# A change to a kernel

A Trainium2 kernel in raw Bass. Each change is traced through the code before it is run; then its result is given, and at the end why.

## The inputs

The reference program's inputs, by name, type and shape:

~~~text
x: float32 [6250, 256]
src: int32 [200000]
dst: int32 [200000]
L0_gnn_W: float32 [3, 256, 256]
L0_gnn_b: float32 [3, 256]
L0_gnn_gamma: float32 [3, 256]
L0_gnn_beta: float32 [3, 256]
L0_ffn_ln_w: float32 [256]
L0_ffn_ln_b: float32 [256]
L0_ffn_W: float32 [256, 256]
L0_ffn_b: float32 [256]
~~~

## The kernel

This version passes the check below. Parts that the changes do not touch are left out, as marked.

~~~python
# ... lines 1 to 6 stand in the diff
F16 = mybir.dt.float16
I32 = mybir.dt.int32
ALU = mybir.AluOpType
ACT = mybir.ActivationFunctionType
AX = mybir.AxisListType
EPS = 1e-5
# ... lines 13 to 15 left out
TS = 7
WIN = 10
WC = 3
RING = 4
F16_TOP = 2.0 ** 14
def pipeline(eng, slots, depth, unroll, stage):
# ... lines 22 to 30 left out
def build_gnn_ffn(nc, x, src, dst, gnn_w, gnn_b, gnn_gamma, gnn_beta, ffn_ln_w, ffn_ln_b, ffn_w, ffn_b, out):
    N, D = x.shape
    E = src.shape[0]
    L = gnn_w.shape[0]
    KC = D // P
    T = -(-N // P)
    LAST = N - (T - 1) * P
# ... lines 38 to 42 left out
    G = T // TS
# ... lines 44 to 49 left out
    KEYS = WIN * T
    root = ExitStack()
    with root:
        def sem(name):
            return root.enter_context(nc.semaphore(name))
        def sb(stack, name, shape, dt=F32):
            return stack.enter_context(nc.sbuf_tensor(name, shape, dt))
        def ps(stack, name, shape, dt=F32):
            return stack.enter_context(nc.psum_tensor(name, shape, dt))
        def dram(name, shape, dt):
            return nc.dram_tensor(name, shape, dt, kind="Internal").ap()
        def row(buf, t):
            return buf[:, bass.ds(t, 1), :].rearrange("p a d -> p (a d)")
        state = sb(root, "state", [P, T, D])
        mv = sb(root, "mv", [P, T, 2])
        rstd = sb(root, "rstd", [P, T])
        neg_half = sb(root, "neg_half", [P, T])
        eps_tile = sb(root, "eps_tile", [P, TS])
        ident = sb(root, "ident", [P, P])
# ... lines 69 to 76 left out
        count_tab = dram("count_tab", [T, P, T * P], F16)
        range_tab = dram("range_tab", [T, 2], F32)
        h_tab = dram("h_tab", [T * P, D], F32)
        gnn = root.enter_context(ExitStack())
        dinv = sb(gnn, "dinv", [P, T])
        degs = sb(gnn, "degs", [P, T])
        scale_up = sb(gnn, "scale_up", [P, L, T])
        scale_down = sb(gnn, "scale_down", [P, L, T])
# ... lines 85 to 87 left out
        iota_part = sb(gnn, "iota_part", [P, 1])
        ident_h = sb(gnn, "ident_h", [P, P], F16)
        ones_h = sb(gnn, "ones_h", [P, 1], F16)
        half_tile = sb(gnn, "half_tile", [P, 2, L])
# ... lines 92 to 97 stand in the diff
        part_done, key_done, minmax_done, tabs_stored = sem("part_done"), sem("key_done"), sem("minmax_done"), sem("tabs_stored")
        stat_done, base_made = sem("stat_done"), sem("base_made")
        thr_loaded, most_loaded, find, idx_made, rows_got, start_stored, start_loaded = (
            sem(s) for s in ("thr_loaded", "most_loaded", "find", "idx_made", "rows_got", "start_stored", "start_loaded"))
        bound, bound_pe, bound_pool = sem("bound"), sem("bound_pe"), sem("bound_pool")
        starts = sb(gnn, "starts", [1, W_ALL], I32)
        with ExitStack() as ph:
# ... lines 105 to 114 left out
            with nc.Block() as block:
# ... lines 116 to 146 left out
                def _(act):
                    for i in range(L):
                        act.dma_start(w_gnn[:, i, :, :],
                                      gnn_w[i, :, :].rearrange("(k p) d -> p k d", p=P)).then_inc(params_loaded, 16)
# ... lines 151 to 157 stand in the diff
                    g.iota(w_base[:, :], [[WIN, WPT]], base=0, channel_multiplier=P,
                           allow_small_or_imprecise_dtypes=True).then_inc(base_made, 1)
                    g.iota(iota_row[:, :], [[1, P]], base=0, channel_multiplier=0, allow_small_or_imprecise_dtypes=True)
                    g.iota(iota_h[:, :], [[1, KEYS]], base=0, channel_multiplier=0, allow_small_or_imprecise_dtypes=True)
# ... lines 162 to 169 left out
                    g.affine_select(out=ident[:, :], in_=ident[:, :], compare_op=ALU.not_equal, fill=1.0,
                                    base=0, pattern=[[-1, P]], channel_multiplier=1).then_inc(const_set, 1)
# ... lines 172 to 224 left out
                def _(pool):
                    pool.wait_ge(idx_made, 1)
                    for g in range(WG):
                        nc.gpsimd.indirect_dma_start(got[:, g, :], None, dst_tab[:, :],
                                                     bass.IndirectOffsetOnAxis(idx[:, g:g + 1], 0)).then_inc(rows_got, 16)
                    pool.wait_ge(bound, 3 * L + 2)
                    nc.gpsimd.tensor_tensor(norm[:, :, :], norm[:, :, :], half_tile[:, :, :], ALU.pow).then_inc(bound_pool, 1)
                @block.tensor
                def _(pe):
                    pe.wait_ge(bound, L)
                    nc.tensor.matmul(wsum_ps[:, :], ones_f[:, :], wsum[:, :], start=True, stop=True).then_inc(bound_pe, 1)
# ... lines 236 to 304 left out
                def is_tile(t):
                    return not isinstance(t, int) or 0 <= t < T
                def late(t, n):
                    return not isinstance(t, int) or t >= n
# ... lines 309 to 400 left out
                def _(dve):
                    nc.vector.tensor_reduce(part_sum[:, :], degs[:, :], AX.X, ALU.add).then_inc(total_made, 1)
                    dve.wait_ge(total_done, 1)
                    nc.vector.tensor_scalar(flag[:, :], total_ps[0:1, :], float(E), None, ALU.is_equal).then_inc(flag_made, 1)
                @block.tensor
                def _(pe):
                    pe.wait_ge(total_made, 1)
                    nc.tensor.matmul(total_ps[:, :], ones_f[:, :], part_sum[:, :], start=True, stop=True).then_inc(total_done, 1)
        def counted(eng):
            return eng.value_load(flag[0:1, 0:1], min_val=0, max_val=1)
        h_stack = gnn.enter_context(ExitStack())
        h_split = sb(h_stack, "h_split", [P, T, 2 * D], F16)
        strips = sb(h_stack, "strips", [P, RING, T * P], F16)
# ... lines 414 to 517 left out
                def _(pool):
                    with pool.If(counted(pool) == 0):
                        nc.gpsimd.iota(kup, [[1, CH]], base=1, channel_multiplier=0,
                                       allow_small_or_imprecise_dtypes=True)
                        nc.gpsimd.iota(kdown, [[-1, CH]], base=CH, channel_multiplier=0,
                                       allow_small_or_imprecise_dtypes=True).then_inc(kdown_set, 1)
# ... lines 524 to 552 left out
        with nc.Block() as block:
            @block.vector
            def _(dve):
                nc.vector.tensor_scalar(degs[:, :], degs[:, :], 1.0, None, ALU.add).then_inc(deg1_made, 1)
                dve.wait_ge(dinv_made, 1)
                for i in range(L):
                    nc.vector.tensor_scalar(scale_up[:, i, :], dinv[:, :], sigma[:, i, 0:1], None, ALU.mult)
                    nc.vector.tensor_scalar(scale_down[:, i, :], dinv[:, :], sigma[:, i, 1:2], None, ALU.mult)
            @block.gpsimd
# ... lines 562 to 589 stand in the diff
            v.tensor_scalar(xr, row(state, t), mv[:, tt, 0:1].rearrange("p a c -> p (a c)"), rstd[:, tt],
                            ALU.subtract, ALU.mult).then_inc(dch, 1)
            if i > 0:
                dve.wait_ge(dch, base + 1)
                v.tensor_tensor(xr, xr, rows3[:, i - 1, 1, :], ALU.mult).then_inc(dch, 1)
                dve.wait_ge(dch, base + 2)
# ... lines 596 to 604 stand in the diff
            bd = 0 if i == 0 else T + (i - 1) * T * per
            with ExitStack() as ph:
                xr = sb(ph, f"{nm}_xr", [P, 2, D])
                xt = sb(ph, f"{nm}_xt", [P, 2, KC, P])
                xt_ps = ps(ph, f"{nm}_xt_ps", [P, 2, 512])
                h_ps = ps(ph, f"{nm}_h_ps", [P, 2, 512])
                with nc.Block() as block:
                    def is_tile(t):
                        return not isinstance(t, int) or 0 <= t < T
                    def late(t, n):
# ... lines 615 to 689 stand in the diff
                def steps(eng, body, tail=None):
                    with eng.Fori(0, T) as t:
                        s0 = entry(eng, t, 0, 0, T * CH)
                        n = entry(eng, t, 1, 1, CH)
                        k0 = entry(eng, t, 2, 0, CH - 1)
                        with eng.Fori(0, n) as j:
                            body(t, s0 + j, k0 + j)
                        if tail:
                            tail(t)
# ... lines 699 to 766 stand in the diff
                            dve.wait_ge(whole_made, T)
                            dve.wait_ge(h_stored, 16 * T)
                            dve.sem_inc(free, 1)
# ... lines 770 to 789 left out
                    def _(pool):
                        with pool.If(counted(pool) == 0):
                            pool.wait_ge(h_stored, 16 * T)
                            def body(t, s, k):
                                kk = nc.s_assert_within(k, 0, CH - 1)
                                pool.wait_ge(free, s + 1)
                                nc.gpsimd.tensor_copy(idx[:, :], src_col[:, bass.ds(kk, 1)]).then_inc(idx_ready, 1)
                                pool.wait_ge(idx_ready, s + 1)
                                pool.sem_inc(idx_seen, 1)
                                nc.gpsimd.indirect_dma_start(rows[:, :], None, h_tab[:, :],
# ... lines 800 to 844 stand in the diff
        fw_sum = sem("fw_sum")
        with ExitStack() as ph:
            w_nat = sb(ph, "w_nat", [P, KC, D])
# ... lines 848 to 859 left out
                def _(sp):
                    sp.dma_start(w_nat[:, :, :], ffn_w.rearrange("(k p) c -> p k c", p=P)).then_inc(fw_loaded, 16)
                    sp.dma_start(fb[:, :], ffn_b.partition_broadcast(P)).then_inc(fw_loaded, 16)
                    with nc.allow_non_contiguous_dma(reason="two vectors onto partitions"):
                        sp.dma_start(lnw[:, :], ffn_ln_w.rearrange("(k p) -> p k", p=P)).then_inc(fw_loaded, 16)
                        sp.dma_start(lnb[:, :], ffn_ln_b.rearrange("(k p) -> p k", p=P)).then_inc(fw_loaded, 16)
# ... lines 866 to 896 left out
        SLOTS = 4
        BANKS = -(-TS // 2)
        Z_LAG, TURN_LAG, VAR_LAG, PE_LAG, H_LAG = 0, 4, 3, 1, 5
# ... lines 900 to 903 left out
        with ExitStack() as ph:
            h2 = sb(ph, "h2", [P, SLOTS, TS, D])
# ... lines 906 to 918 left out
            def late(s, n):
                return not isinstance(s, int) or s >= n
            with nc.Block() as block:
                @block.scalar
                def _(act):
                    def turn_out(s, u, j):
# ... lines 925 to 928 left out
                        nc.scalar.activation(zt[:, u, 4 * j:4 * j + 2 * tiles(j), :].rearrange("p a b -> p (a b)"),
                                             zt_ps[j][:, 0:n], ACT.Copy).then_inc(zt_copied, 1)
                    def stage(k, u):
                        if on(k):
                            if late(k, G):
                                act.wait_ge(h_done, (k - G + 1) * BANKS)
# ... lines 935 to 941 stand in the diff
                                turn_out(s, (u - TURN_LAG) % 2, j)
                        s = k - 2
                        if on(s):
                            act.wait_ge(h2_done, s + 1)
# ... lines 946 to 956 left out
                def _(dve):
                    v = nc.vector
                    def stage(k, u):
                        s = k - 1
                        if on(s):
# ... lines 962 to 968 stand in the diff
                            for j in range(BANKS):
                                dve.wait_ge(prod_done, s * BANKS + j + 1)
# ... lines 971 to 977 stand in the diff
                        s = k - VAR_LAG
                        if on(s):
                            dve.wait_ge(z_done, s + 1)
                            for i in range(TS):
                                last = v.bn_stats(zst[:, i, :], z[:, (u - VAR_LAG) % SLOTS, i, :])
# ... lines 983 to 1009 left out
                def _(pe):
# ... lines 1011 to 1018 left out
                    def multiply(s, u, j):
# ... lines 1020 to 1022 left out
                        for a in range(tiles(j)):
                            for c in range(KC):
                                last = nc.tensor.matmul(h_ps[j][:, a * D:(a + 1) * D], zt[:, u, 4 * j + 2 * a + c, :],
                                                        w_scan[:, c, :], start=c == 0, stop=c == KC - 1)
                        last.then_inc(prod_done, 1)
                    def stage(k, u):
# ... lines 1029 to 1036 left out
        out_made = sem("out_made")
        out_stored = sem("out_stored")
        with nc.Block() as block:
            @block.vector
# ... lines 1041 to 1055 stand in the diff
def kernel(**inputs):
    import numpy as _np
    import concourse.bacc as _bacc
# ... lines 1059 to 1071 left out
~~~

## The check

Each version is built for the chip and then run in the instruction-level simulator with its race detector on. The run must end, and the outputs must be finite and agree with the reference within bounds. A version can fail by a data race, a semaphore race, a deadlock, NaN or inf, wrong values, a read of memory that it has not written, or a refusal by the build. The simulator fills memory that was never written with NaN and refuses most reads of bytes that still belong to an earlier tile.

## Change 1, to the kernel above

~~~diff
--- before.py
+++ after.py
@@ -1,6 +1,6 @@
 import concourse.bass as bass
 from concourse import mybir
-from contextlib import ExitStack
+from contextlib import ExitStack, nullcontext
 P = 128
 F32 = mybir.dt.float32
 BF16 = mybir.dt.bfloat16
@@ -92,6 +92,7 @@
         ones_f = sb(gnn, "ones_f", [P, P])
         stats6 = sb(gnn, "stats6", [P, T, 6])
         w_gnn = sb(gnn, "w_gnn", [P, L, KC, D])
+        cols2 = sb(gnn, "cols2", [P, L, 2, KC])
         rows3 = sb(gnn, "rows3", [P, L, 3, D])
         x_loaded, edges_loaded, params_loaded = sem("x_loaded"), sem("edges_loaded"), sem("params_loaded")
         pad_set, const_set = sem("pad_set"), sem("const_set")
@@ -151,7 +152,11 @@
                         for j, v in enumerate((gnn_b, gnn_gamma, gnn_beta)):
                             act.dma_start(rows3[:, i, j, :],
                                           v[i:i + 1, :].partition_broadcast(P)).then_inc(params_loaded, 16)
-                    act.wait_ge(params_loaded, 16 * 4 * L)
+                        with nc.allow_non_contiguous_dma(reason="two vectors onto partitions"):
+                            for j, v in enumerate((gnn_gamma, gnn_beta)):
+                                act.dma_start(cols2[:, i, j, :],
+                                              v[i, :].rearrange("(k p) -> p k", p=P)).then_inc(params_loaded, 16)
+                    act.wait_ge(params_loaded, 16 * 6 * L)
                 @block.gpsimd
                 def _(pool):
                     g = nc.gpsimd
@@ -562,28 +567,32 @@
             def _(pool):
                 pool.wait_ge(deg1_made, 1)
                 nc.gpsimd.tensor_tensor(dinv[:, :], degs[:, :], neg_half[:, :], ALU.pow).then_inc(dinv_made, 1)
-        stat_steps, rstd_ready = sem("stat_steps"), sem("rstd_ready")
-        def rstd_of_rows(name, turn):
-            small, base = stat_steps, 7 * turn
+        stat_steps, stat_steps_only, rstd_ready = sem("stat_steps"), sem("stat_steps_only"), sem("rstd_ready")
+        def only(eng, always):
+            return nullcontext() if always else eng.If(counted(eng) == 0)
+        def rstd_of_rows(name, turn, always=True):
+            small, base = stat_steps if always else stat_steps_only, 7 * turn
             with ExitStack() as ph:
                 half = sb(ph, f"{name}_half", [P, T])
                 with nc.Block() as block:
                     @block.vector
                     def _(dve):
-                        v = nc.vector
-                        v.tensor_tensor(mv[:, :, 0], stats6[:, :, 1], stats6[:, :, 4], ALU.add).then_inc(small, 1)
-                        v.tensor_tensor(half[:, :], stats6[:, :, 1], stats6[:, :, 4], ALU.subtract).then_inc(small, 1)
-                        v.tensor_tensor(mv[:, :, 1], stats6[:, :, 2], stats6[:, :, 5], ALU.add).then_inc(small, 1)
-                        dve.wait_ge(small, base + 3)
-                        v.tensor_scalar(mv[:, :, 0], mv[:, :, 0], 0.5, None, ALU.mult).then_inc(small, 1)
-                        v.scalar_tensor_tensor(half[:, :], half[:, :], 0.25, half[:, :], ALU.mult, ALU.mult).then_inc(small, 1)
-                        v.tensor_scalar(mv[:, :, 1], mv[:, :, 1], 1.0 / D, EPS, ALU.mult, ALU.add).then_inc(small, 1)
-                        dve.wait_ge(small, base + 6)
-                        v.tensor_tensor(mv[:, :, 1], mv[:, :, 1], half[:, :], ALU.add).then_inc(small, 1)
+                        with only(dve, always):
+                            v = nc.vector
+                            v.tensor_tensor(mv[:, :, 0], stats6[:, :, 1], stats6[:, :, 4], ALU.add).then_inc(small, 1)
+                            v.tensor_tensor(half[:, :], stats6[:, :, 1], stats6[:, :, 4], ALU.subtract).then_inc(small, 1)
+                            v.tensor_tensor(mv[:, :, 1], stats6[:, :, 2], stats6[:, :, 5], ALU.add).then_inc(small, 1)
+                            dve.wait_ge(small, base + 3)
+                            v.tensor_scalar(mv[:, :, 0], mv[:, :, 0], 0.5, None, ALU.mult).then_inc(small, 1)
+                            v.scalar_tensor_tensor(half[:, :], half[:, :], 0.25, half[:, :], ALU.mult, ALU.mult).then_inc(small, 1)
+                            v.tensor_scalar(mv[:, :, 1], mv[:, :, 1], 1.0 / D, EPS, ALU.mult, ALU.add).then_inc(small, 1)
+                            dve.wait_ge(small, base + 6)
+                            v.tensor_tensor(mv[:, :, 1], mv[:, :, 1], half[:, :], ALU.add).then_inc(small, 1)
                     @block.gpsimd
                     def _(pool):
-                        pool.wait_ge(small, base + 7)
-                        nc.gpsimd.tensor_tensor(rstd[:, :], mv[:, :, 1], neg_half[:, :], ALU.pow).then_inc(rstd_ready, 1)
+                        with only(pool, always):
+                            pool.wait_ge(small, base + 7)
+                            nc.gpsimd.tensor_tensor(rstd[:, :], mv[:, :, 1], neg_half[:, :], ALU.pow).then_inc(rstd_ready, 1)
         def layer_input(dve, i, t, xr, dch, base):
             v = nc.vector
             tt = bass.ds(t, 1)
@@ -596,9 +605,10 @@
                 v.tensor_tensor(xr, xr, rows3[:, i - 1, 2, :], ALU.add).then_inc(dch, 1)
                 dve.wait_ge(dch, base + 3)
                 v.tensor_scalar(xr, xr, 0.0, None, ALU.max).then_inc(dch, 1)
+        xr_made, y_made = sem("xr_made"), sem("y_made")
         x_made, x_turned, xt_copied, prod, hi_made, lo_made, dch = (
             sem(s) for s in ("x_made", "x_turned", "xt_copied", "prod", "hi_made", "lo_made", "input_steps"))
-        def layer_product(i):
+        def layer_product(i, always=True):
             nm = f"l{i}p"
             per = 1 if i == 0 else 4
             b = i * T
@@ -615,75 +625,251 @@
                         return not isinstance(t, int) or t >= n
                     @block.vector
                     def _(dve):
-                        def stage(k, u):
-                            if is_tile(k):
-                                if late(k, 2):
-                                    dve.wait_ge(x_turned, b + k - 1)
-                                layer_input(dve, i, k, xr[:, u, :], dch, bd + k * per)
-                                dve.wait_ge(dch, bd + (k + 1) * per)
-                                dve.sem_inc(x_made, 1)
-                            t = k - 2
-                            if is_tile(t) and late(k, 2):
-                                dve.wait_ge(hi_made, b + t + 1)
-                                nc.vector.scalar_tensor_tensor(row(h_split, t)[:, D:2 * D], h_ps[:, u, 0:D],
-                                                               scale_up[:, i, bass.ds(t, 1)], row(h_split, t)[:, 0:D],
-                                                               ALU.mult, ALU.subtract).then_inc(lo_made, 1)
-                        pipeline(dve, T, 2, 2, stage)
+                        with only(dve, always):
+                            def stage(k, u):
+                                if is_tile(k):
+                                    if late(k, 2):
+                                        dve.wait_ge(x_turned, b + k - 1)
+                                    layer_input(dve, i, k, xr[:, u, :], dch, bd + k * per)
+                                    dve.wait_ge(dch, bd + (k + 1) * per)
+                                    dve.sem_inc(x_made, 1)
+                                t = k - 2
+                                if is_tile(t) and late(k, 2):
+                                    dve.wait_ge(hi_made, b + t + 1)
+                                    nc.vector.scalar_tensor_tensor(row(h_split, t)[:, D:2 * D], h_ps[:, u, 0:D],
+                                                                   scale_up[:, i, bass.ds(t, 1)], row(h_split, t)[:, 0:D],
+                                                                   ALU.mult, ALU.subtract).then_inc(lo_made, 1)
+                            pipeline(dve, T, 2, 2, stage)
                     @block.tensor
                     def _(pe):
-                        def stage(k, u):
-                            if is_tile(k):
-                                pe.wait_ge(x_made, b + k + 1)
-                                if late(k, 2):
-                                    pe.wait_ge(xt_copied, b + k - 1)
-                                for c in range(KC):
-                                    last = nc.tensor.transpose(xt_ps[:, u, c * P:(c + 1) * P],
-                                                               xr[:, u, c * P:(c + 1) * P], ident[:, :])
-                                last.then_inc(x_turned, 1)
-                            t = k - 1
-                            if is_tile(t):
-                                pe.wait_ge(xt_copied, b + t + 1)
-                                if late(k, 4):
-                                    pe.wait_ge(lo_made, b + t - 1)
-                                for c in range(KC):
-                                    last = nc.tensor.matmul(h_ps[:, 1 - u, 0:D], xt[:, 1 - u, c, :], w_gnn[:, i, c, :],
-                                                            start=c == 0, stop=c == KC - 1)
-                                last.then_inc(prod, 1)
-                        pipeline(pe, T, 4, 2, stage)
+                        with only(pe, always):
+                            def stage(k, u):
+                                if is_tile(k):
+                                    pe.wait_ge(x_made, b + k + 1)
+                                    if late(k, 2):
+                                        pe.wait_ge(xt_copied, b + k - 1)
+                                    for c in range(KC):
+                                        last = nc.tensor.transpose(xt_ps[:, u, c * P:(c + 1) * P],
+                                                                   xr[:, u, c * P:(c + 1) * P], ident[:, :])
+                                    last.then_inc(x_turned, 1)
+                                t = k - 1
+                                if is_tile(t):
+                                    pe.wait_ge(xt_copied, b + t + 1)
+                                    if late(k, 4):
+                                        pe.wait_ge(lo_made, b + t - 1)
+                                    for c in range(KC):
+                                        last = nc.tensor.matmul(h_ps[:, 1 - u, 0:D], xt[:, 1 - u, c, :], w_gnn[:, i, c, :],
+                                                                start=c == 0, stop=c == KC - 1)
+                                    last.then_inc(prod, 1)
+                            pipeline(pe, T, 4, 2, stage)
                     @block.scalar
                     def _(act):
-                        def stage(k, u):
-                            if is_tile(k):
-                                act.wait_ge(x_turned, b + k + 1)
-                                if late(k, 2):
-                                    act.wait_ge(prod, b + k - 1)
-                                nc.scalar.activation(xt[:, u, :, :].rearrange("p c n -> p (c n)"), xt_ps[:, u, 0:D],
-                                                     ACT.Copy).then_inc(xt_copied, 1)
-                            t = k - 1
-                            if is_tile(t):
-                                act.wait_ge(prod, b + t + 1)
-                                nc.scalar.activation(row(h_split, t)[:, 0:D], h_ps[:, 1 - u, 0:D], ACT.Copy,
-                                                     scale=scale_up[:, i, bass.ds(t, 1)]).then_inc(hi_made, 1)
-                        pipeline(act, T, 2, 2, stage)
+                        with only(act, always):
+                            def stage(k, u):
+                                if is_tile(k):
+                                    act.wait_ge(x_turned, b + k + 1)
+                                    if late(k, 2):
+                                        act.wait_ge(prod, b + k - 1)
+                                    nc.scalar.activation(xt[:, u, :, :].rearrange("p c n -> p (c n)"), xt_ps[:, u, 0:D],
+                                                         ACT.Copy).then_inc(xt_copied, 1)
+                                t = k - 1
+                                if is_tile(t):
+                                    act.wait_ge(prod, b + t + 1)
+                                    nc.scalar.activation(row(h_split, t)[:, 0:D], h_ps[:, 1 - u, 0:D], ACT.Copy,
+                                                         scale=scale_up[:, i, bass.ds(t, 1)]).then_inc(hi_made, 1)
+                            pipeline(act, T, 2, 2, stage)
+        def await_slot(eng, s, i, t, n):
+            if not isinstance(t, int) or t >= n:
+                eng.wait_ge(s, i * T + t - n + 1)
+            elif i > 0:
+                eng.wait_ge(s, i * T - (T - 1 - t) % n)
+        def counted_layers():
+            h_ab = (h_split[:, :, :], state[:, :, :].bitcast(F16))
+            c_loaded = [sem(f"c_loaded{r}") for r in range(RING)]
+            strip_done, low_out, both, biased, seen, stat_ch, tile_rstd = (
+                sem(s) for s in ("strip_done", "low_out", "both", "biased", "seen", "stat_ch", "tile_rstd"))
+            x_in_loaded = [sem(f"x_in_loaded{u}") for u in range(2)]
+            y_ch = sem("y_ch")
+            loads = [len(range(r, T, RING)) for r in range(RING)]
+            DEPTH = 4
+            with ExitStack() as ph:
+                low = sb(ph, "low", [P, 2, D])
+                total = sb(ph, "total", [P, 2, D])
+                xr = sb(ph, "xr", [P, 2, D])
+                xt = sb(ph, "xt", [P, 2, KC, P])
+                x_in = sb(ph, "x_in", [P, 2, D])
+                tiny = sb(ph, "tiny", [P, 4])
+                acc = [ps(ph, f"acc{r}", [P, 512]) for r in range(RING)]
+                xt_ps = ps(ph, "xt_ps", [P, 2, 512])
+                h_ps = ps(ph, "h_ps_l", [P, 2, 512])
+                def is_tile(t):
+                    return not isinstance(t, int) or 0 <= t < T
+                def stat(t, c):
+                    return stats6[:, bass.ds(t, 1), c:c + 1].rearrange("p a c -> p (a c)")
+                def mean(t):
+                    return mv[:, bass.ds(t, 1), 0:1].rearrange("p a c -> p (a c)")
+                def variance(t):
+                    return mv[:, bass.ds(t, 1), 1:2].rearrange("p a c -> p (a c)")
+                with nc.Block() as block:
+                    @block.sync
+                    def _(sp):
+                        with sp.If(counted(sp) == 1):
+                            for i in range(L):
+                                def stage(t, r):
+                                    if is_tile(t):
+                                        await_slot(sp, strip_done, i, t, RING)
+                                        sp.dma_start(strips[:, r, :],
+                                                     count_tab[bass.ds(t, 1), :, :].rearrange("a p m -> p (a m)"))\
+                                          .then_inc(c_loaded[r], 16)
+                                pipeline(sp, T, RING, RING, stage)
+                    @block.tensor
+                    def _(pe):
+                        with pe.If(counted(pe) == 1):
+                            for i in range(L):
+                                h_in = h_ab[i % 2]
+                                def stage(k, r):
+                                    if is_tile(k):
+                                        pe.wait_ge(c_loaded[r], i * loads[r] * 16 + (k - r) * (16 // RING) + 16)
+                                        await_slot(pe, both, i, k, RING)
+                                        nc.tensor.matmul(acc[r][:, :], ident_h[:, :], row(h_in, k), start=True, stop=False)
+                                        for s in range(T):
+                                            last = nc.tensor.matmul(acc[r][:, :], strips[:, r, s * P:(s + 1) * P],
+                                                                    h_in[:, s, :], start=False, stop=s == T - 1)
+                                        last.then_inc(strip_done, 1)
+                                    if i == L - 1:
+                                        return
+                                    t, u, n = k - 1, (r - 1) % 2, i + 1
+                                    if is_tile(t):
+                                        pe.wait_ge(xr_made, i * T + t + 1)
+                                        await_slot(pe, xt_copied, n, t, 2)
+                                        for c in range(KC):
+                                            last = nc.tensor.transpose(xt_ps[:, u, c * P:(c + 1) * P],
+                                                                       xr[:, u, c * P:(c + 1) * P], ident[:, :])
+                                        last.then_inc(x_turned, 1)
+                                    t, u = k - 2, r % 2
+                                    if is_tile(t):
+                                        pe.wait_ge(xt_copied, n * T + t + 1)
+                                        await_slot(pe, lo_made, n, t, 2)
+                                        for c in range(KC):
+                                            last = nc.tensor.matmul(h_ps[:, u, 0:D], xt[:, u, c, :], w_gnn[:, n, c, :],
+                                                                    start=c == 0, stop=c == KC - 1)
+                                        last.then_inc(prod, 1)
+                                pipeline(pe, T, DEPTH, RING, stage)
+                                if i < L - 1:
+                                    pe.wait_ge(hi_made, (i + 2) * T)
+                                    pe.wait_ge(lo_made, (i + 2) * T)
+                    @block.scalar
+                    def _(act):
+                        with act.If(counted(act) == 1):
+                            for i in range(L):
+                                h_out = h_ab[(i + 1) % 2]
+                                def stage(k, r):
+                                    if i == L - 1 and is_tile(k):
+                                        if not isinstance(k, int) or k >= 2:
+                                            act.wait_ge(y_ch, 4 * (k - 1))
+                                        if isinstance(k, int) and k == T - 1:
+                                            act.dma_start(x_in[0:LAST, r % 2, :], x[(T - 1) * P:N, :])\
+                                               .then_inc(x_in_loaded[r % 2], 16)
+                                        else:
+                                            act.dma_start(x_in[:, r % 2, :], x[bass.ds(k * P, P), :])\
+                                               .then_inc(x_in_loaded[r % 2], 16)
+                                    if is_tile(k):
+                                        act.wait_ge(strip_done, i * T + k + 1)
+                                        await_slot(act, both, i, k, 2)
+                                        nc.scalar.activation(low[:, r % 2, :], acc[r][:, D:2 * D], ACT.Copy).then_inc(low_out, 1)
+                                    if i == L - 1:
+                                        return
+                                    t, u, n = k - 1, (r - 1) % 2, i + 1
+                                    if is_tile(t):
+                                        act.wait_ge(x_turned, n * T + t + 1)
+                                        await_slot(act, prod, n, t, 2)
+                                        for c in range(KC):
+                                            last = nc.scalar.activation(xt[:, u, c, :], xt_ps[:, u, c * P:(c + 1) * P],
+                                                                        ACT.Relu, scale=cols2[:, i, 0, c:c + 1],
+                                                                        bias=cols2[:, i, 1, c:c + 1])
+                                        last.then_inc(xt_copied, 1)
+                                    t, u = k - 2, r % 2
+                                    if is_tile(t):
+                                        act.wait_ge(prod, n * T + t + 1)
+                                        nc.scalar.activation(row(h_out, t)[:, 0:D], h_ps[:, u, 0:D], ACT.Copy,
+                                                             scale=scale_up[:, n, bass.ds(t, 1)]).then_inc(hi_made, 1)
+                                pipeline(act, T, DEPTH, RING, stage)
+                    @block.vector
+                    def _(dve):
+                        v = nc.vector
+                        def statistics(base, t):
+                            dve.wait_ge(stat_ch, base + 1)
+                            v.tensor_tensor(tiny[:, 0:1], stat(t, 1), stat(t, 4), ALU.subtract).then_inc(stat_ch, 1)
+                            v.scalar_tensor_tensor(tiny[:, 1:2], stat(t, 2), D * EPS, stat(t, 5), ALU.add, ALU.add)\
+                             .then_inc(stat_ch, 1)
+                            dve.wait_ge(stat_ch, base + 3)
+                            v.scalar_tensor_tensor(mean(t), tiny[:, 0:1], -0.5, stat(t, 1), ALU.mult, ALU.add)\
+                             .then_inc(stat_ch, 1)
+                            v.scalar_tensor_tensor(tiny[:, 2:3], tiny[:, 0:1], 0.25, tiny[:, 0:1], ALU.mult, ALU.mult)\
+                             .then_inc(stat_ch, 1)
+                            dve.wait_ge(stat_ch, base + 5)
+                            v.scalar_tensor_tensor(variance(t), tiny[:, 1:2], 1.0 / D, tiny[:, 2:3], ALU.mult, ALU.add)\
+                             .then_inc(stat_ch, 1)
+                        with dve.If(counted(dve) == 1):
+                            for i in range(L):
+                                h_out = h_ab[(i + 1) % 2]
+                                def stage(k, r):
+                                    u = r % 2
+                                    if is_tile(k):
+                                        g = i * T + k
+                                        dve.wait_ge(low_out, g + 1)
+                                        v.tensor_tensor(total[:, u, :], acc[r][:, 0:D], low[:, u, :], ALU.add).then_inc(both, 1)
+                                        dve.wait_ge(both, g + 1)
+                                        v.scalar_tensor_tensor(total[:, u, :], total[:, u, :], scale_down[:, i, bass.ds(k, 1)],
+                                                               rows3[:, i, 0, :], ALU.mult, ALU.add).then_inc(biased, 1)
+                                        dve.wait_ge(biased, g + 1)
+                                        dve.sem_inc(seen, 1)
+                                        v.bn_stats(row(stats6, k), total[:, u, :]).then_inc(stat_ch, 1)
+                                        statistics(g * 6, k)
+                                        dve.wait_ge(tile_rstd, g + 1)
+                                        if i < L - 1:
+                                            await_slot(dve, x_turned, i + 1, k, 2)
+                                        v.tensor_scalar(xr[:, u, :], total[:, u, :], mean(k), rstd[:, bass.ds(k, 1)],
+                                                        ALU.subtract, ALU.mult).then_inc(xr_made, 1)
+                                        if i == L - 1:
+                                            dve.wait_ge(xr_made, g + 1)
+                                            v.tensor_tensor(xr[:, u, :], xr[:, u, :], rows3[:, i, 1, :], ALU.mult).then_inc(y_ch, 1)
+                                            dve.wait_ge(y_ch, 4 * k + 1)
+                                            v.tensor_tensor(xr[:, u, :], xr[:, u, :], rows3[:, i, 2, :], ALU.add).then_inc(y_ch, 1)
+                                            dve.wait_ge(y_ch, 4 * k + 2)
+                                            dve.wait_ge(x_in_loaded[u], (k - u) * 8 + 16)
+                                            v.scalar_tensor_tensor(row(state, k), xr[:, u, :], 0.0, x_in[:, u, :],
+                                                                   ALU.max, ALU.add).then_inc(y_ch, 1)
+                                            dve.wait_ge(y_ch, 4 * k + 3)
+                                            dve.sem_inc(y_ch, 1)
+                                            v.bn_stats(row(stats6, k), row(state, k))
+                                    t, n = k - 2, i + 1
+                                    if i < L - 1 and is_tile(t):
+                                        dve.wait_ge(hi_made, n * T + t + 1)
+                                        v.scalar_tensor_tensor(row(h_out, t)[:, D:2 * D], h_ps[:, u, 0:D],
+                                                               scale_up[:, n, bass.ds(t, 1)], row(h_out, t)[:, 0:D],
+                                                               ALU.mult, ALU.subtract).then_inc(lo_made, 1)
+                                pipeline(dve, T, DEPTH, RING, stage)
+                    @block.gpsimd
+                    def _(pool):
+                        with pool.If(counted(pool) == 1):
+                            for i in range(L):
+                                def stage(t, r):
+                                    if is_tile(t):
+                                        pool.wait_ge(stat_ch, (i * T + t + 1) * 6)
+                                        nc.gpsimd.tensor_tensor(rstd[:, bass.ds(t, 1)], variance(t), neg_half[:, 0:1],
+                                                                ALU.pow).then_inc(tile_rstd, 1)
+                                pipeline(pool, T, DEPTH, RING, stage)
         def layer_sum(i):
             nm = f"l{i}s"
-            c_loaded = [sem(f"{nm}_c_loaded{r}") for r in range(RING)]
-            strip_done, low_out, both, biased, seen = (sem(f"{nm}_{s}") for s in ("strip_done", "low_out", "both", "biased", "seen"))
             whole_made, h_stored, idx_ready, idx_seen, rows_ready, hot_ready, summed, free, iota_set, g_biased = (
                 sem(f"{nm}_{s}") for s in ("whole", "h_stored", "idx", "idx_seen", "rows", "hot", "summed", "free", "iota", "g_biased"))
             with ExitStack() as ph:
-                low = sb(ph, f"{nm}_low", [P, 2, D])
-                total = sb(ph, f"{nm}_total", [P, 2, D])
                 idx = sb(ph, f"{nm}_idx", [P, 1], I32)
                 rows = sb(ph, f"{nm}_rows", [P, D])
                 hot = sb(ph, f"{nm}_hot", [P, P])
                 tile_iota = sb(ph, f"{nm}_iota_t", [P, P])
-                acc = [ps(ph, f"{nm}_acc{r}", [P, 512]) for r in range(RING)]
                 sum_ps = ps(ph, f"{nm}_ps", [P, D])
-                def is_tile(t):
-                    return not isinstance(t, int) or 0 <= t < T
-                def late(t, n):
-                    return not isinstance(t, int) or t >= n
                 def entry(eng, t, c, least, most):
                     return eng.value_load(tab[0:1, bass.ds(t, 1), c:c + 1].rearrange("p a b -> p (a b)"),
                                           min_val=least, max_val=most)
@@ -699,68 +885,23 @@
                 with nc.Block() as block:
                     @block.sync
                     def _(sp):
-                        with sp.If(counted(sp) == 1):
-                            def stage(t, r):
-                                if is_tile(t):
-                                    if late(t, RING):
-                                        sp.wait_ge(strip_done, t - RING + 1)
-                                    sp.dma_start(strips[:, r, :],
-                                                 count_tab[bass.ds(t, 1), :, :].rearrange("a p m -> p (a m)"))\
-                                      .then_inc(c_loaded[r], 16)
-                            pipeline(sp, T, RING, RING, stage)
-                        with sp.Else():
+                        with sp.If(counted(sp) == 0):
                             with sp.Fori(0, T) as t:
                                 sp.wait_ge(whole_made, t + 1)
                                 sp.dma_start(h_tab[bass.ds(t * P, P), :], row(state, t)).then_inc(h_stored, 16)
                     @block.tensor
                     def _(pe):
-                        with pe.If(counted(pe) == 1):
-                            def stage(t, r):
-                                if is_tile(t):
-                                    pe.wait_ge(c_loaded[r], (t - r) * (16 // RING) + 16)
-                                    if late(t, RING):
-                                        pe.wait_ge(both, t - RING + 1)
-                                    nc.tensor.matmul(acc[r][:, :], ident_h[:, :], row(h_split, t), start=True, stop=False)
-                                    for s in range(T):
-                                        last = nc.tensor.matmul(acc[r][:, :], strips[:, r, s * P:(s + 1) * P],
-                                                                h_split[:, s, :], start=False, stop=s == T - 1)
-                                    last.then_inc(strip_done, 1)
-                            pipeline(pe, T, RING, RING, stage)
-                        with pe.Else():
+                        with pe.If(counted(pe) == 0):
                             def body(t, s, k):
                                 pe.wait_ge(rows_ready, (s + 1) * 16)
                                 pe.wait_ge(hot_ready, s + 1)
                                 pe.wait_ge(free, s + 1)
                                 nc.tensor.matmul(sum_ps[:, :], hot[:, :], rows[:, :], start=True, stop=True).then_inc(summed, 1)
                             steps(pe, body)
-                    @block.scalar
-                    def _(act):
-                        with act.If(counted(act) == 1):
-                            def stage(t, r):
-                                if is_tile(t):
-                                    act.wait_ge(strip_done, t + 1)
-                                    if late(t, 2):
-                                        act.wait_ge(both, t - 1)
-                                    nc.scalar.activation(low[:, r % 2, :], acc[r][:, D:2 * D], ACT.Copy).then_inc(low_out, 1)
-                            pipeline(act, T, RING, RING, stage)
                     @block.vector
                     def _(dve):
                         v = nc.vector
-                        with dve.If(counted(dve) == 1):
-                            def stage(t, r):
-                                if is_tile(t):
-                                    dve.wait_ge(low_out, t + 1)
-                                    if late(t, 2):
-                                        dve.wait_ge(biased, t - 1)
-                                    v.tensor_tensor(total[:, r % 2, :], acc[r][:, 0:D], low[:, r % 2, :], ALU.add).then_inc(both, 1)
-                                    dve.wait_ge(both, t + 1)
-                                    v.scalar_tensor_tensor(row(state, t), total[:, r % 2, :], scale_down[:, i, bass.ds(t, 1)],
-                                                           rows3[:, i, 0, :], ALU.mult, ALU.add).then_inc(biased, 1)
-                                    dve.wait_ge(biased, t + 1)
-                                    dve.sem_inc(seen, 1)
-                                    v.bn_stats(row(stats6, t), row(state, t))
-                            pipeline(dve, T, RING, RING, stage)
-                        with dve.Else():
+                        with dve.If(counted(dve) == 0):
                             with dve.Fori(0, T) as t:
                                 v.tensor_tensor(row(state, t), row(h_split, t)[:, 0:D], row(h_split, t)[:, D:2 * D],
                                                 ALU.add).then_inc(whole_made, 1)
@@ -800,45 +941,50 @@
                                                              bass.IndirectOffsetOnAxis(idx[:, 0:1], 0)).then_inc(rows_ready, 16)
                             steps(pool, body)
         rstd_of_rows("x", 0)
+        layer_product(0)
+        counted_layers()
         for i in range(L):
-            layer_product(i)
+            if i > 0:
+                layer_product(i, False)
             layer_sum(i)
-            rstd_of_rows(f"l{i}", i + 1)
-        h_stack.close()
-        resid = sb(root, "resid", [P, T, D])
-        w_scan = sb(root, "w_scan", [P, KC, D])
-        b_scan = sb(root, "b_scan", [P, D])
-        fin, x_again, x_zero, y_made = sem("fin"), sem("x_again"), sem("x_zero"), sem("y_made")
+            rstd_of_rows(f"l{i}", i, False)
+        fin, x_again, x_zero = sem("fin"), sem("x_again"), sem("x_zero")
         with ExitStack() as ph:
+            x_tile = sb(ph, "x_tile", [P, D])
             xr = sb(ph, "fin_x", [P, D])
             with nc.Block() as block:
                 @block.sync
                 def _(sp):
-                    sp.wait_ge(x_zero, 1)
-                    for g in range(G):
-                        full = min((g + 1) * TS, T - 1)
-                        sp.dma_start(resid[:, g * TS:full, :],
-                                     x[g * TS * P:full * P, :].rearrange("(t p) d -> p t d", p=P)).then_inc(x_again, 16)
-                    sp.dma_start(resid[0:LAST, T - 1, :], x[(T - 1) * P:N, :]).then_inc(x_again, 16)
+                    with sp.If(counted(sp) == 0):
+                        with sp.Fori(0, T - 1) as t:
+                            sp.wait_ge(x_zero, t + 1)
+                            sp.dma_start(x_tile[:, :], x[bass.ds(t * P, P), :]).then_inc(x_again, 16)
+                        sp.wait_ge(x_zero, T)
+                        sp.dma_start(x_tile[0:LAST, :], x[(T - 1) * P:N, :]).then_inc(x_again, 16)
                 @block.vector
                 def _(dve):
-                    nc.vector.memset(resid[:, T - 1, :], 0.0).then_inc(x_zero, 1)
-                    dve.wait_ge(x_again, 16 * (G + 1))
-                    with dve.Fori(0, T) as t:
-                        layer_input(dve, L, t, xr[:, :], fin, t * 5)
-                        dve.wait_ge(fin, t * 5 + 4)
-                        nc.vector.tensor_tensor(row(resid, t), row(resid, t), xr[:, :], ALU.add).then_inc(fin, 1)
-                        dve.wait_ge(fin, t * 5 + 5)
-                        dve.sem_inc(y_made, 1)
-                        nc.vector.bn_stats(row(stats6, t), row(resid, t))
-        rstd_of_rows("y", L + 1)
+                    with dve.If(counted(dve) == 0):
+                        nc.vector.memset(x_tile[:, :], 0.0).then_inc(x_zero, 1)
+                        with dve.Fori(0, T) as t:
+                            layer_input(dve, L, t, xr[:, :], fin, t * 4)
+                            dve.wait_ge(fin, t * 4 + 4)
+                            dve.wait_ge(x_again, (t + 1) * 16)
+                            nc.vector.tensor_tensor(row(state, t), x_tile[:, :], xr[:, :], ALU.add).then_inc(x_zero, 1)
+                            dve.wait_ge(x_zero, t + 2)
+                            dve.sem_inc(y_made, 1)
+                            nc.vector.bn_stats(row(stats6, t), row(state, t))
+        rstd_of_rows("y", 1)
+        h_stack.close()
+        resid = state
+        scan_h = sb(root, "scan_h", [P, T, D])
+        w_scan = sb(root, "w_scan", [P, KC, D])
+        b_scan = sb(root, "b_scan", [P, D])
         with nc.Block() as block:
             @block.vector
             def _(dve):
-                with dve.Fori(0, T) as t:
-                    tt = bass.ds(t, 1)
-                    nc.vector.tensor_scalar(row(state, t), row(resid, t), mv[:, tt, 0:1].rearrange("p a c -> p (a c)"),
-                                            rstd[:, tt], ALU.subtract, ALU.mult)
+                for t in range(T):
+                    nc.vector.tensor_scalar(scan_h[:, t, :], resid[:, t, :], mv[:, t, 0:1], rstd[:, t:t + 1],
+                                            ALU.subtract, ALU.mult)
         fw_loaded = sem("fw_loaded")
         fw_turned = sem("fw_turned")
         fw_dve = sem("fw_dve")
@@ -935,7 +1081,7 @@
                             if late(k, SLOTS):
                                 act.wait_ge(z_done, k - SLOTS + 1)
                             g = k % G
-                            nc.scalar.activation(h2[:, u, :, :], state[:, bass.ds(g * TS, TS), :], ACT.Tanh).then_inc(tanh_done, 1)
+                            nc.scalar.activation(h2[:, u, :, :], scan_h[:, bass.ds(g * TS, TS), :], ACT.Tanh).then_inc(tanh_done, 1)
                         s = k - TURN_LAG
                         if on(s):
                             for j in range(BANKS // 2):
@@ -962,7 +1108,7 @@
                             dve.wait_ge(tanh_done, s + 1)
                             w = (u - 1) % SLOTS
                             v.scalar_tensor_tensor(h2[:, w, :, :], h2[:, w, :, :], RES_SCALE,
-                                                   state[:, bass.ds((s % G) * TS, TS), :], ALU.mult, ALU.add).then_inc(h2_done, 1)
+                                                   scan_h[:, bass.ds((s % G) * TS, TS), :], ALU.mult, ALU.add).then_inc(h2_done, 1)
                         s = k - H_LAG
                         if on(s):
                             dve.wait_ge(rstd_done, s + 1)
@@ -971,7 +1117,7 @@
                                 for a in range(tiles(j)):
                                     i = 2 * j + a
                                     last = v.scalar_tensor_tensor(
-                                        state[:, bass.ds((s % G) * TS + i, 1), :].rearrange("p a d -> p (a d)"),
+                                        scan_h[:, bass.ds((s % G) * TS + i, 1), :].rearrange("p a d -> p (a d)"),
                                         h_ps[j][:, a * D:(a + 1) * D], zrs[:, (u - H_LAG) % SLOTS, i:i + 1], b_scan[:, :],
                                         ALU.mult, ALU.add)
                                 last.then_inc(h_done, 1)
@@ -1041,15 +1187,15 @@
             def _(dve):
                 for g in range(G):
                     a = slice(g * TS, (g + 1) * TS)
-                    nc.vector.tensor_tensor(state[:, a, :], state[:, a, :], resid[:, a, :], ALU.add).then_inc(out_made, 1)
+                    nc.vector.tensor_tensor(scan_h[:, a, :], scan_h[:, a, :], resid[:, a, :], ALU.add).then_inc(out_made, 1)
             @block.sync
             def _(sp):
                 for g in range(G):
                     sp.wait_ge(out_made, g + 1)
                     full = min((g + 1) * TS, T - 1)
                     sp.dma_start(out[g * TS * P:full * P, :].rearrange("(t p) d -> p t d", p=P),
-                                 state[:, g * TS:full, :]).then_inc(out_stored, 16)
-                sp.dma_start(out[(T - 1) * P:N, :], state[0:LAST, T - 1, :]).then_inc(out_stored, 16)
+                                 scan_h[:, g * TS:full, :]).then_inc(out_stored, 16)
+                sp.dma_start(out[(T - 1) * P:N, :], scan_h[0:LAST, T - 1, :]).then_inc(out_stored, 16)
                 sp.wait_ge(out_stored, 16 * (G + 1))
 _INS = ["x", "src", "dst", "L0_gnn_W", "L0_gnn_b", "L0_gnn_gamma", "L0_gnn_beta",
         "L0_ffn_ln_w", "L0_ffn_ln_b", "L0_ffn_W", "L0_ffn_b"]
~~~

### Trace

1. The hunks in order.
 - Import: `nullcontext`.
 - `cols2` [P,L,2,KC] with 2L more loads; the wait on `params_loaded` goes from 16·4·L to 16·6·L.
 - `rstd_of_rows` and `layer_product` gain `only(...)`; the conditional form counts on `stat_steps_only`.
 - `counted_layers`: all layers in one block. `h_ab` alternates `h_split` with `state` viewed as F16. Buffers are `low`, `total`, `xr`, `xt`, `x_in`, `tiny`; PSUM holds `acc` ×4, `xt_ps`, `h_ps`.
 - `layer_sum` keeps only the branch for `counted == 0`.
 - The final residual add is in `counted_layers`, or in a guarded block that uses `x_tile`.
 - `resid = state`; the FFN state becomes `scan_h` (tanh, residual, update, output).

2. `cols2`: is a gamma value placed where the transposed tile needs it? `v[i, :].rearrange("(k p) -> p k", p=P)` puts feature k·128+p on partition p. `xt[:, u, c, :]` holds features c·128+p on partitions, so `scale=cols2[:, i, 0, c:c + 1]` with the beta bias and `ACT.Relu` equals the old multiply, add and max. Four loads plus two per layer make 96·L, the count waited for. An ACTIVATE takes [128,1] pointer scale and bias, as the Trainium skill states on its ScalarE page.

3. `rstd_of_rows`: "x" uses base 0 and "y" base 7, both on `stat_steps`. The fallback layers use 7·i on the other semaphore, from 0. Either run-time branch leaves `stat_steps` at 7 before "y", so the bases hold.

4. Layer counts: `layer_product(0)` leaves `x_turned`, `xt_copied`, `prod`, `hi_made`, `lo_made` at T. The counted path then treats n=i+1 with base n·T. On the fallback path `layer_product(1, False)` also starts from b=T. Only one path runs, so both bases agree.

5. `await_slot`: t=0, n=4, i=1, T=21 waits for 21−(20%4)=21. Tile 20 is the previous user of slot 0, and count 21 includes it. t=1 waits for 21−(19%4)=18, tile 17 in slot 1. A middle t=10 at i=1 waits for 28, which includes tile 6 (21+7). Correct at both seams.

6. Strips: can a load's count be met early? `c_loaded[r]` is per slot; k=r+4m waits for 16m+16 above `loads[r]*16` per layer. SP issues a slot again only after `strip_done`, so one DMA is outstanding per semaphore.

7. `acc`: PE waits on `both` for k−4 before overwriting a bank. ACT reads the low half after `strip_done`; DVE reads the other half only after `low_out`. The same-bank reads are therefore ordered. `low` is reused after `both` for k−2. The new PSUM is 4+2+2=8 banks if the other tensors are closed; `layer_sum`'s own bank is opened later.

8. Does any stage wait on a later one? At stage k PE sums strip k, transposes k−1 (needs `xr_made` of DVE stage k−1), and multiplies k−2 (needs `xt_copied` from ACT stage k−1 and `lo_made` of k−4). ACT's `hi` for k−2 follows its `xt` for k−1, which needs only DVE stage k−1. DVE stage k ends with `hi_made` for k−2, from ACT stage k. At k=0 all back waits point to the previous layer, and at k=T+1 only the product tails remain. No cycle forms.

9. Is `h_out` overwritten while PE still reads it as the previous layer's `h_in`? ACT first passes `strip_done >= i*T + k + 1`, so all earlier-layer strips are finished. In the other direction PE waits for `hi_made` and `lo_made` at (i+2)·T before layer i+1. Both directions are closed.

10. Last layer: is `state` still an input when DVE writes `row(state, k)`? `h_ab[(L-1) % 2]` is `h_split` for odd L and `state` for even L. With even L, strip k+1 would read every row of `state` while row k gets fp32 results. L comes from an input shape. For L=3, layer 2 reads `h_split` and the write is safe. This stays a conditional risk.

11. Statistics: six `stat_ch` increments per tile, with waits at base+1, +3, +5; Pool waits for 6(g+1). Mean is m1−0.5(m1−m4); variance is (M1+M2+D·EPS)/D+0.25d². Pool's `rstd` column is read after `tile_rstd`. Rewriting that column next layer comes after `hi_made` for the whole layer, which implies the earlier `xr_made`.

12. `xr` and `total`: `xr[u]` is rewritten after `x_turned` for k−2. In the last layer no such wait exists, but DVE has passed `hi_made` of every tile of the layer before, which follows their transposes; its own reads are covered by `y_ch`. `total[u]` is overwritten at k after the k−2 `tensor_scalar` read it on the same engine. DVE is a strict FIFO whose next op starts when the pipe is empty, and in stage k−1 it waits for `both`, `biased` and `stat_ch`, raised by its own ops after that read, so the read is covered. Cross-op RAWs on `total` wait for `both` and `biased`.

13. `x_in`: ACT waits `y_ch >= 4(k−1)`, which is tile k−2 complete (three ops and `sem_inc`). DVE waits 16m+16 for k=u+2m. The final tile loads LAST rows; the others keep tile T−3's finite data and are not output. The `k == T - 1` branch needs an integer last k. `pipeline` is left out, so this rests on its peeled remainder.

14. Fallback tail: memset gives `x_zero`=1; load t waits t+1, the add raises it to t+2. `fin` takes 4 per tile. One `x_again` load is outstanding. Consistent. Whether left-out lines of the fallback body use a removed name such as `seen` is not visible.

15. FFN: `scan_h` is fully written before the tanh reads, and every printed use of old `state` became `scan_h`; the output add takes `resid`=`state`, which holds x plus the GNN result. It replaces `resid` at equal size after `h_stack.close()`. The phase adds about five small two-row buffers; the total cannot be formed.

16. Weighing: no printed line fails on its own. The riskiest access is the `state` overwrite, closed by `h_in = h_ab[i % 2]` being `h_split` in the last layer when L is odd. Left are an even L (a data race), the integer last tile and hidden names. The forecast is a pass, with moderate doubt.

Verdict before the run: it passes the check (chance of passing: 72 in 100).

### Result

The version passed the check.

## Why change 1 passed

A near version deadlocked:

~~~text
DeadlockException: Deadlock detected!
simulate(): machine quiescent with 10 timeline(s) still parked — deadlock:
  Core 0: DVE waits for an instruction of its own.
  The program has branches, so an instruction said to be still to come may never run.
  Core 0: DVE is stuck at I-10501 (TensorScalarPtr, kernel.py:586): stat_steps (Sem150) is 10 and must be >= 31. DVE I-10501 (TensorScalarPtr, kernel.py:586) would add 1, but DVE is stuck at it; 3 more instructions would add to it.
[cut]
~~~

From that version to this one:

~~~diff
--- before.py
+++ after.py
@@ -568,9 +568,9 @@
                 pool.wait_ge(deg1_made, 1)
                 nc.gpsimd.tensor_tensor(dinv[:, :], degs[:, :], neg_half[:, :], ALU.pow).then_inc(dinv_made, 1)
-        stat_steps, rstd_ready = sem("stat_steps"), sem("rstd_ready")
+        stat_steps, stat_steps_only, rstd_ready = sem("stat_steps"), sem("stat_steps_only"), sem("rstd_ready")
         def only(eng, always):
             return nullcontext() if always else eng.If(counted(eng) == 0)
         def rstd_of_rows(name, turn, always=True):
-            small, base = stat_steps, 7 * turn
+            small, base = stat_steps if always else stat_steps_only, 7 * turn
             with ExitStack() as ph:
                 half = sb(ph, f"{name}_half", [P, T])
@@ -948,5 +948,5 @@
                 layer_product(i, False)
             layer_sum(i)
-            rstd_of_rows(f"l{i}", i + 1, False)
+            rstd_of_rows(f"l{i}", i, False)
         fin, x_again, x_zero = sem("fin"), sem("x_again"), sem("x_zero")
         with ExitStack() as ph:
@@ -974,5 +974,5 @@
                             dve.sem_inc(y_made, 1)
                             nc.vector.bn_stats(row(stats6, t), row(state, t))
-        rstd_of_rows("y", L + 1)
+        rstd_of_rows("y", 1)
         h_stack.close()
         resid = state
~~~

Easiest to break is the semaphore budget around blocks that a run may skip. `rstd_of_rows` fixes its waits when the kernel is built, from `base = 7 * turn`, but `only(dve, always)` skips the layer calls at run time when `counted` is 1.

In the near version "x" and "y" shared `stat_steps` with the guarded layer calls, and "y" had turn `L + 1`. The run stopped with `stat_steps` at 10 and a wait for 31. "x" gave 7 and the first three operations of "y" gave 3. With base+3 = 31 the base is 28, so `L + 1` is 4 and L is 3. Three layer calls of seven increments, 21 in all, never came: 10 against 31.

Here `small, base = stat_steps if always else stat_steps_only, 7 * turn` puts skippable increments on their own semaphore. `rstd_of_rows("y", 1)` has base 7, which "x" always reaches, so its first wait is 10. The layer calls use turn `i` and count from 0 whenever they run.

The rule comes from the code and the message: a wait outside a branch may count only increments that every path makes. The fallback path is counted by hand; no run shown establishes which path the check took beyond the counted one in the near run.

On a chip. No chip run of this version is shown, and a pass in the simulator leaves that open.

The trace in hindsight. The forecast was right, and step 3 decided it, with bases 0, 7 and 7·i recounted correctly. Step 8's "needs only DVE stage k−1" is false: ACT's copy waits for `x_turned`, which PE adds in stage k after strip k, and for `prod`; no cycle follows. Step 12's "whose next op starts when the pipe is empty" is false as a general statement: the Trainium skill says that a next op that is not held starts earlier. Step 5's T=21 is a guess, though its arithmetic is right. Step 10's open doubt closes: the message gives L=3, so the last layer reads `h_split`. Step 13 rested on the left-out `pipeline`; step 14 left hidden names of the fallback body open, and the build accepted them.

To carry over. When work that increments a shared semaphore is moved under a run-time branch, recount every later unconditional wait for each path, and check that its base counts only increments that all paths make.
